# Start-up reordering of the gated FFN kernel: context scores, weight quantisation and the staging memory they use

A Trainium2 kernel in raw Bass, reviewed for correctness before it was run.

## The reference

~~~python
import numpy as np
import jax
import jax.numpy as jnp
def _softmax(x, axis=-1):
    return jax.nn.softmax(x, axis=axis)
def _gelu(x):
    return jax.nn.gelu(x, approximate=True)
def _silu(x):
    return jax.nn.silu(x)
def _sigmoid(x):
    return jax.nn.sigmoid(x)
def _layernorm(x, axis=-1, eps=1e-05):
    m = jnp.mean(x, axis=axis, keepdims=True)
    v = jnp.var(x, axis=axis, keepdims=True)
    return (x - m) / jnp.sqrt(v + eps)
def _scatter_add(tgt, idx, src, axis=0):
    return tgt.at[idx].add(src)
def _segment_sum(src, seg, n):
    return jax.ops.segment_sum(src, seg, n)
kernel_name = 'mk_flamingo_gated_d1_seqx_r4_f5d297'
def setup_inputs(seed: int=0):
    np.random.seed(seed)
    _w = jnp.asarray
    def _rec_inputs():
        import jax
        import jax.numpy as jnp
        _rk = jax.random.key(seed)
        x = 0.5 + 0.2887 * jax.random.normal(jax.random.fold_in(_rk, 1), (4, 512, 512), jnp.float32)
        _lenS = 512 - jax.random.randint(jax.random.fold_in(_rk, 7), (4,), 0, max(1, 512 // 4) + 1, jnp.int32)
        _lenS2 = 512 - jax.random.randint(jax.random.fold_in(_rk, 8), (4,), 0, max(1, 512 // 4) + 1, jnp.int32)
        _ctx_512P = jax.random.normal(jax.random.fold_in(_rk, 11), (4, 16, 128), jnp.float32)
        _ctx_512c = jax.random.dirichlet(jax.random.fold_in(_rk, 511), 0.3 * jnp.ones((16,), jnp.float32), (4, 512))
        _ctx_512t = jnp.einsum('bsk,bkd->bsd', _ctx_512c, _ctx_512P)
        _ctx_512t = _ctx_512t * jax.lax.rsqrt(jnp.mean(jnp.square(_ctx_512t)) + 1e-12) * 0.953939
        ctx_512 = 7.22013e-05 + 1.00017 * (_ctx_512t + 0.3 * jax.random.normal(jax.random.fold_in(_rk, 611), (4, 512, 128), jnp.float32))
        _g = jax.random.normal(jax.random.fold_in(_rk, 9001), (2, 1), jnp.float32)
        _g = jnp.sign(_g) * jnp.maximum(jnp.abs(_g), 1.0) + (_g == 0) * 1.0
        g_xattn = _g[0]
        g_ffn = _g[1]
        return (x, ctx_512, g_xattn, g_ffn)
    x, ctx_512, g_xattn, g_ffn = _rec_inputs()
    def _L0_xattn_setup():
        import jax, jax.numpy as jnp
        import numpy as np
        P_ASEM = 0.6
        key = jax.random.key(seed)
        k1, k2, k3 = jax.random.split(key, 3)
        B, N, D = (8, 512, 128)
        x = jax.random.normal(k1, (B, N, D), dtype=jnp.float32)
        adj = jax.random.uniform(k2, (B, N, N), dtype=jnp.float32)
        bound = 1.0 / np.sqrt(2 * D)
        W = jax.random.uniform(k3, (1, 2 * D), dtype=jnp.float32, minval=-bound, maxval=bound)
        b = jnp.zeros((1,), dtype=jnp.float32)
        return {'x': x, 'adj': adj, 'W': W, 'b': b}
    _L0_xattn_all = _L0_xattn_setup()
    _L0_xattn_in = {k: v for k, v in _L0_xattn_all.items() if k in ('W', 'b')}
    del _L0_xattn_all
    def _L0_ffn_setup():
        import jax, jax.numpy as jnp
        import numpy as np
        EPS = 1e-05
        def _rmsnorm(x, eps=1e-06):
            return x * jax.lax.rsqrt(jnp.mean(x * x, axis=-1, keepdims=True) + eps)
        def _act_quant(x):
            scale = 127.0 / jnp.clip(jnp.max(jnp.abs(x), axis=-1, keepdims=True), EPS)
            return jnp.clip(jnp.round(x * scale), -128, 127) / scale
        def _weight_quant(w):
            scale = 1.0 / jnp.clip(jnp.mean(jnp.abs(w)), EPS)
            return jnp.clip(jnp.round(w * scale), -1, 1) / scale
        def _ste(a, q):
            return a + jax.lax.stop_gradient(q - a)
        def _bitlinear(x, w):
            xn = _rmsnorm(x)
            xq = _ste(xn, _act_quant(xn))
            wq = _ste(w, _weight_quant(w))
            return jnp.einsum('bsd,hd->bsh', xq, wq)
        key = jax.random.key(seed)
        k_x, k1, k2, k3 = jax.random.split(key, 4)
        B, S, D, H = (4, 1024, 512, 1408)
        return {'x': jax.random.normal(k_x, (B, S, D), dtype=jnp.float32), 'w1': jax.random.normal(k1, (H, D), dtype=jnp.float32) * 0.02, 'w2': jax.random.normal(k2, (H, D), dtype=jnp.float32) * 0.02, 'w3': jax.random.normal(k3, (D, H), dtype=jnp.float32) * 0.02}
    _L0_ffn_all = _L0_ffn_setup()
    _L0_ffn_in = {k: v for k, v in _L0_ffn_all.items() if k in ('w1', 'w2', 'w3')}
    del _L0_ffn_all
    return {'x': x, 'ctx_512': ctx_512, 'g_xattn': g_xattn, 'g_ffn': g_ffn, 'L0_xattn_W': _L0_xattn_in['W'], 'L0_xattn_b': _L0_xattn_in['b'], 'L0_ffn_w1': _L0_ffn_in['w1'], 'L0_ffn_w2': _L0_ffn_in['w2'], 'L0_ffn_w3': _L0_ffn_in['w3']}
def reference(x, ctx_512, g_xattn, g_ffn, L0_xattn_W, L0_xattn_b, L0_ffn_w1, L0_ffn_w2, L0_ffn_w3):
    import jax
    import jax.numpy as jnp
    def _L0_xattn_ref(x, adj, W, b):
        import jax, jax.numpy as jnp
        import numpy as np
        P_ASEM = 0.6
        D = x.shape[-1]
        Wi = W[:, :D]
        Wj = W[:, D:]
        si = jnp.einsum('bnd,d->bn', x, Wi[0])
        sj = jnp.einsum('bnd,d->bn', x, Wj[0])
        xij = jax.nn.sigmoid(si[:, :, None] + sj[:, None, :] + b[0])
        return P_ASEM * xij + (1.0 - P_ASEM) * adj
    def _L0_ffn_ref(x, w1, w2, w3):
        import jax, jax.numpy as jnp
        import numpy as np
        EPS = 1e-05
        def _rmsnorm(x, eps=1e-06):
            return x * jax.lax.rsqrt(jnp.mean(x * x, axis=-1, keepdims=True) + eps)
        def _act_quant(x):
            scale = 127.0 / jnp.clip(jnp.max(jnp.abs(x), axis=-1, keepdims=True), EPS)
            return jnp.clip(jnp.round(x * scale), -128, 127) / scale
        def _weight_quant(w):
            scale = 1.0 / jnp.clip(jnp.mean(jnp.abs(w)), EPS)
            return jnp.clip(jnp.round(w * scale), -1, 1) / scale
        def _ste(a, q):
            return a + jax.lax.stop_gradient(q - a)
        def _bitlinear(x, w):
            xn = _rmsnorm(x)
            xq = _ste(xn, _act_quant(xn))
            wq = _ste(w, _weight_quant(w))
            return jnp.einsum('bsd,hd->bsh', xq, wq)
        gate = jax.nn.silu(_bitlinear(x, w1))
        up = _bitlinear(x, w2)
        return _bitlinear(gate * up, w3)
    x = x + jnp.tanh(g_xattn[0]) * _L0_xattn_ref(ctx_512, _layernorm(x, axis=-1), L0_xattn_W, L0_xattn_b)
    x = x + jnp.tanh(g_ffn[0]) * _L0_ffn_ref(_layernorm(x, axis=-1), L0_ffn_w1, L0_ffn_w2, L0_ffn_w3)
    return x
_drawn_inputs = setup_inputs
def setup_inputs(seed=0):
    import zlib
    import numpy as np
    out = dict(_drawn_inputs(seed))
    spreads = {}
    factors = {}
    for name, (base, spread) in spreads.items():
        noise = np.random.default_rng([zlib.crc32(name.encode()), seed]).standard_normal(out[name].shape)
        drawn = base * np.exp(spread * noise) if base else spread * noise
        out[name] = jnp.asarray(drawn.astype(out[name].dtype))
    for name, factor in factors.items():
        out[name] = (out[name] * factor).astype(out[name].dtype)
    return out
~~~

## The kernel before

This version passed the check below.

~~~python
from contextlib import ExitStack
import concourse.bass as bass
from concourse import mybir
ALU = mybir.AluOpType
ACT = mybir.ActivationFunctionType
F32 = mybir.dt.float32
F16 = mybir.dt.float16
AX_X = mybir.AxisListType.X
P = 128
BANK = 512
LN_EPS = 1e-5
RMS_EPS = 1e-6
QUANT_EPS = 1e-5
QMAX = 127.0
OFFSET = 1536.0
ROUND = float(2 ** 23 + 0x406600)
PRE = 3
XQ = 6
AHEAD = 3
def flamingo_gated_ffn(nc, x, ctx_in, g_xattn, g_ffn, W, b, w1, w2, w3, out):
    B, N, D = x.shape
    DC = ctx_in.shape[2]
    H = w1.shape[0]
    T = B * N // P
    TB = N // P
    KD = D // P
    KH = H // P
    CHUNKS = [(c, min(c + BANK, H)) for c in range(0, H, BANK)]
    NC = len(CHUNKS)
    WCOUNT = float(H * D)
    x_t = x.rearrange("b (t p) d -> (b t) p d", p=P)
    out_t = out.rearrange("b (t p) d -> (b t) p d", p=P)
    ctx_t = ctx_in.rearrange("b (t p) d -> b p t d", p=P)
    w_t = [w1.rearrange("(t p) d -> p t d", p=P), w2.rearrange("(t p) d -> p t d", p=P),
           w3.rearrange("(t p) h -> p t h", p=P)]
    W_ROWS = [KH, KH, KD]
    PIECES = [[(0, 3), (3, 6), (6, 9), (9, 11)], [(0, 3), (3, 6), (6, 9), (9, 11)],
              [(0, 1), (1, 2), (2, 3), (3, 4)]]
    NP = 4
    GROUPS = [(j, min(j + 2, KH)) for j in range(0, KH, 2)]
    NG = len(GROUPS)
    HALVES = [(0, 8), (8, KH)]
    es = ExitStack()
    with es:
        def sb(name, shape, dt=F32):
            return es.enter_context(nc.sbuf_tensor(name, shape, dt))
        def sem(name):
            return es.enter_context(nc.semaphore(name))
        ident16 = sb("ident16", [P, P], F16)
        ident32 = sb("ident32", [P, P])
        ones = sb("ones", [P, P])
        minus_half = sb("minus_half", [P, 1])
        w_cols = sb("w_cols", [P, 2])
        wj_wide = sb("wj_wide", [P, P])
        b_col = sb("b_col", [P, 1])
        g_cols = sb("g_cols", [P, 2])
        t_cols = sb("t_cols", [P, 2])
        t03 = sb("t03", [P, 1])
        t04 = sb("t04", [P, 2])
        sj_wide = sb("sj_wide", [P, B, N])
        si_half = sb("si_half", [P, T])
        x_ring = sb("x_ring", [P, 4, D])
        th_ring = sb("th_ring", [P, 2, D])
        x1_all = sb("x1_all", [P, T, D])
        xn_ring = sb("xn_ring", [P, 4, D])
        xqT = sb("xqT", [P, XQ, KD, P], F16)
        raw_room = sb("raw_room", [P, KH * D])
        raw2 = sb("raw2", [P, KH * D])
        raw3 = sb("raw3", [P, KH * D])
        h_ring = raw_room[:, 0:3 * H].rearrange("p (s h) -> p s h", s=3)
        hqT = raw_room[:, 3 * H:4 * H].bitcast(F16).rearrange("p (s k t) -> p s k t", s=2, k=KH)
        raw = [raw_room[:, :].rearrange("p (t d) -> p t d", d=D), raw2[:, :].rearrange("p (t d) -> p t d", d=D),
               raw3[:, :].rearrange("p (t h) -> p t h", h=H)]
        raw_low = [raw_room[:, :].bitcast(F16).rearrange("p (t d u) -> p t d u", d=D, u=2)[:, :, :, 0],
                   raw2[:, :].bitcast(F16).rearrange("p (t d u) -> p t d u", d=D, u=2)[:, :, :, 0],
                   raw3[:, :].bitcast(F16).rearrange("p (t h u) -> p t h u", h=H, u=2)[:, :, :, 0]]
        wT = [sb("w1T", [P, KD, H], F16), sb("w2T", [P, KD, H], F16), sb("w3T", [P, KH, D], F16)]
        g_ring = sb("g_ring", [P, 4 * H])
        gate = g_ring[:, :].rearrange("p (s h) -> p s h", s=4)
        ctx_sb = raw3[:, 0:T * DC].rearrange("p (t d) -> p t d", d=DC)
        ctxT = raw3[:, T * DC:T * DC + B * N].rearrange("p (b n) -> p b n", b=B)
        junk = sb("junk", [P, 2, 3 * D], F16)
        junk_x = sb("junk_x", [P, 2, D], F16)
        out_ring = sb("out_ring", [P, 2, D])
        bn = sb("bn", [P, T, 6])
        ln1 = sb("ln1", [P, T, 2])
        ln1_ve = sb("ln1_ve", [P, T])
        ln1_r = sb("ln1_r", [P, T])
        ln1_nu = sb("ln1_nu", [P, T])
        slope = sb("slope", [P, T])
        icept = sb("icept", [P, T])
        x1_sum = sb("x1_sum", [P, T])
        x1_sq = sb("x1_sq", [P, T])
        x1_ve = sb("x1_ve", [P, T])
        rnorm = sb("rnorm", [P, T])
        neg_mean = sb("neg_mean", [P, T])
        x_max = sb("x_max", [P, T])
        x_step = sb("x_step", [P, T])
        x_scale = sb("x_scale", [P, T])
        deq = sb("deq", [P, T, 2])
        h_sq = sb("h_sq", [P, T])
        h_max = sb("h_max", [P, T])
        h_ms = sb("h_ms", [P, T])
        h_r = sb("h_r", [P, T])
        h_floor = sb("h_floor", [P, T])
        h_step = sb("h_step", [P, T])
        h_scale = sb("h_scale", [P, T])
        h_norm_step = sb("h_norm_step", [P, T])
        h_deq = sb("h_deq", [P, T])
        w_abs = sb("w_abs", [P, 3, NP])
        w_tot = sb("w_tot", [P, 3])
        w_step = sb("w_step", [P, 3])
        w_neg = sb("w_neg", [P, 3])
        w_scale = sb("w_scale", [P, 3])
        w3_deq = sb("w3_deq", [P, 1])
        ps = [es.enter_context(nc.psum_tensor(f"ps{i}", [P, BANK], F32)) for i in range(8)]
        ps_gate, ps_up, ps_tr, ps_x, ps_y = ps[0:2], ps[2:4], ps[4:6], ps[6], ps[7]
        ps_tr16 = [t[:, :].bitcast(F16) for t in ps_tr]
        ps_x16 = ps_x[:, :].bitcast(F16)
        w_cols_in = sem("w_cols_in")
        small_in = sem("small_in")
        ctx_ld = [sem(f"ctx_ld{i}") for i in range(B)]
        x_in = [sem(f"x_in{i}") for i in range(4)]
        w_in = [[sem(f"w_in{w}_{i}") for i in range(NP)] for w in range(3)]
        consts = sem("consts")
        gates_th = sem("gates_th")
        smalls_v = sem("smalls_v")
        smalls_p = sem("smalls_p")
        wj_ready = sem("wj_ready")
        t_ready = sem("t_ready")
        ctxT_ps = sem("ctxT_ps")
        ctxT_sb = sem("ctxT_sb")
        sj_ps = sem("sj_ps")
        sj_sb = sem("sj_sb")
        si_ps = sem("si_ps")
        si_sb = sem("si_sb")
        w_abs_done = sem("w_abs_done")
        w_sum_ps = sem("w_sum_ps")
        w_scaled = sem("w_scaled")
        w_clip = sem("w_clip")
        w_q = sem("w_q")
        wT_ps = sem("wT_ps")
        wT_sb = sem("wT_sb")
        stats1 = sem("stats1")
        affine_done = sem("affine_done")
        slopes = sem("slopes")
        tanh_done = sem("tanh_done")
        x1_done = sem("x1_done")
        x1_sq_done = sem("x1_sq_done")
        xn_done = sem("xn_done")
        x_scaled = sem("x_scaled")
        xq_done = sem("xq_done")
        xT_ps = sem("xT_ps")
        xT_sb = sem("xT_sb")
        deq_done = sem("deq_done")
        gate_ps = sem("gate_ps")
        silu_done = sem("silu_done")
        up_ps = sem("up_ps")
        h_done = sem("h_done")
        h_sq_done = sem("h_sq_done")
        h_maxed = sem("h_maxed")
        h_floored = sem("h_floored")
        h_scaled = sem("h_scaled")
        hq_done = sem("hq_done")
        h_deq_done = sem("h_deq_done")
        hT_ps = sem("hT_ps")
        hT_sb = sem("hT_sb")
        y_ps = sem("y_ps")
        out_done = sem("out_done")
        out_st = [sem(f"out_st{i}") for i in range(2)]
        block = es.enter_context(nc.Block())
        @block.sync
        def _(sp):
            def load_x(i):
                if i >= 4:
                    sp.wait_ge(x1_done, i - 3)
                sp.dma_start(x_ring[:, i % 4, :], x_t[i]).then_inc(x_in[i % 4], 16)
            def load_w(w):
                for k, (lo, hi) in enumerate(PIECES[w]):
                    sp.dma_start(raw[w][:, lo:hi, :], w_t[w][:, lo:hi, :]).then_inc(w_in[w][k], 16)
            def load_ctx(n):
                sp.dma_start(ctx_sb[:, n * TB:(n + 1) * TB, :], ctx_t[n]).then_inc(ctx_ld[n], 16)
            w_halves = W.rearrange("o (a d) -> a d o", a=2)
            sp.dma_start(w_cols[:, 0:1], w_halves[0]).then_inc(w_cols_in, 16)
            sp.dma_start(w_cols[:, 1:2], w_halves[1]).then_inc(w_cols_in, 16)
            load_ctx(0)
            sp.dma_start(g_cols[:, 0:1], g_xattn.rearrange("(o a) -> o a", o=1).broadcast_to([P, 1])).then_inc(small_in, 16)
            sp.dma_start(g_cols[:, 1:2], g_ffn.rearrange("(o a) -> o a", o=1).broadcast_to([P, 1])).then_inc(small_in, 16)
            sp.dma_start(b_col[:, :], b.rearrange("(o a) -> o a", o=1).broadcast_to([P, 1])).then_inc(small_in, 16)
            load_x(0)
            load_x(1)
            load_w(0)
            load_x(2)
            load_x(3)
            for n in range(1, B):
                load_ctx(n)
            load_w(1)
            load_x(4)
            load_x(5)
            sp.wait_ge(si_ps, 2)
            load_w(2)
            load_x(6)
            load_x(7)
            for t in range(T + 2):
                if t + 8 < T:
                    load_x(t + 8)
                if t >= 2:
                    sp.wait_ge(out_done, t - 1)
                    sp.dma_start(out_t[t - 2], out_ring[:, t % 2, :]).then_inc(out_st[t % 2], 16)
            for s in range(2):
                sp.wait_ge(out_st[s], 16 * (T // 2))
        @block.gpsimd
        def _(pool):
            g = nc.gpsimd
            chain = [0]
            def link(ins):
                chain[0] += 1
                ins.then_inc(smalls_p, 1)
                pool.wait_ge(smalls_p, chain[0])
            g.memset(ones[:, :], 1.0).then_inc(consts, 1)
            link(g.memset(ident32[:, :], 0.0))
            g.affine_select(out=ident32[:, :], in_=ident32[:, :], compare_op=ALU.not_equal, fill=1.0,
                            base=0, pattern=[[-1, P]], channel_multiplier=1).then_inc(consts, 1)
            link(g.memset(ident16[:, :], 0.0))
            g.affine_select(out=ident16[:, :], in_=ident16[:, :], compare_op=ALU.not_equal, fill=1.0,
                            base=0, pattern=[[-1, P]], channel_multiplier=1).then_inc(consts, 1)
            link(g.memset(minus_half[:, :], -0.5))
            def slope_x(i):
                c = slice(i, i + 1)
                pool.wait_ge(stats1, i + 1)
                link(g.tensor_scalar(ln1_ve[:, c], ln1[:, c, 1], LN_EPS, None, ALU.add))
                link(g.tensor_tensor(ln1_r[:, c], ln1_ve[:, c], minus_half[:, :], ALU.pow))
                if i == 0:
                    pool.wait_ge(t_ready, 1)
                link(g.tensor_scalar(ln1_nu[:, c], ln1_r[:, c], t04[:, 1:2], None, ALU.mult))
                g.tensor_scalar(slope[:, c], ln1_r[:, c], t04[:, 0:1], 1.0, ALU.mult, ALU.add).then_inc(slopes, 1)
                g.tensor_scalar(icept[:, c], ln1[:, c, 0], ln1_nu[:, c], t03[:, 0:1], ALU.mult,
                                ALU.add).then_inc(slopes, 1)
            def normalise_x1(i):
                c = slice(i, i + 1)
                pool.wait_ge(x1_done, i + 1)
                g.tensor_scalar(neg_mean[:, c], x1_sum[:, c], -1.0 / D, None, ALU.mult)
                pool.wait_ge(x1_sq_done, i + 1)
                link(g.tensor_scalar(x1_ve[:, c], x1_sq[:, c], (1.0 + RMS_EPS) / D ** 3, RMS_EPS * LN_EPS, ALU.mult, ALU.add))
                link(g.tensor_tensor(rnorm[:, c], x1_ve[:, c], minus_half[:, :], ALU.pow))
                if i >= 4:
                    pool.wait_ge(xT_ps, i - 3)
                g.tensor_scalar(xn_ring[:, i % 4, :], x1_all[:, i, :], neg_mean[:, c], rnorm[:, c],
                                ALU.add, ALU.mult).then_inc(xn_done, 1)
            def round_x(i):
                pool.wait_ge(x_scaled, i + 1)
                xs = xn_ring[:, i % 4, :]
                g.tensor_scalar(xs, xs, x_scale[:, i:i + 1], ROUND, ALU.mult, ALU.add).then_inc(xq_done, 1)
            def round_w(w):
                for n, (lo, hi) in enumerate(GROUPS if w < 2 else PIECES[w]):
                    pool.wait_ge(w_clip, w * NG + n + 1)
                    r = raw[w][:, lo:hi, :]
                    g.tensor_scalar(r, r, w_scale[:, w:w + 1], ROUND, ALU.mult, ALU.add).then_inc(w_q, 1)
            def floor_h(t):
                c = slice(t, t + 1)
                pool.wait_ge(h_sq_done, t + 1)
                link(g.tensor_scalar(h_ms[:, c], h_sq[:, c], 1.0 / H, RMS_EPS, ALU.mult, ALU.add))
                link(g.tensor_tensor(h_r[:, c], h_ms[:, c], minus_half[:, :], ALU.pow))
                g.tensor_scalar(h_floor[:, c], h_ms[:, c], h_r[:, c], QUANT_EPS / QMAX, ALU.mult,
                                ALU.mult).then_inc(h_floored, 1)
            def round_h(t):
                c = slice(t, t + 1)
                pool.wait_ge(h_scaled, t + 1)
                r = h_ring[:, t % 3, :]
                g.tensor_scalar(r, r, h_scale[:, c], ROUND, ALU.mult, ALU.add).then_inc(hq_done, 1)
                if t == 0:
                    pool.wait_ge(w_scaled, 3)
                g.tensor_scalar(h_deq[:, c], h_step[:, c], h_r[:, c], w3_deq[:, 0:1], ALU.mult,
                                ALU.mult).then_inc(h_deq_done, 1)
            for i in (0, 1):
                slope_x(i)
            for i in (0, 1):
                normalise_x1(i)
            for i in (0, 1):
                round_x(i)
            round_w(0)
            for i in (2, 3):
                slope_x(i)
            for i in (2, 3):
                normalise_x1(i)
            for i in (2, 3):
                round_x(i)
            slope_x(4)
            round_w(1)
            normalise_x1(4)
            slope_x(5)
            round_w(2)
            for t in range(T + 1):
                if t >= 1:
                    round_h(t - 1)
                if t + 4 < T:
                    round_x(t + 4)
                if t + 5 < T:
                    normalise_x1(t + 5)
                if t + 6 < T:
                    slope_x(t + 6)
                if t < T:
                    floor_h(t)
        @block.scalar
        def _(act):
            s = nc.scalar
            def evac_ctx(n):
                act.wait_ge(ctxT_ps, n + 1)
                s.activation(ctxT[:, n, :], ps_up[0][:, :], ACT.Copy).then_inc(ctxT_sb, 1)
                act.wait_ge(sj_ps, n + 1)
                s.activation(sj_wide[:, n, :], ps_up[1][:, :], ACT.Copy).then_inc(sj_sb, 1)
            def sum_w(w):
                for k, (lo, hi) in enumerate(PIECES[w]):
                    n = w * NP + k
                    if n >= 2:
                        act.wait_ge(w_abs_done, n - 1)
                    act.wait_ge(w_in[w][k], 16)
                    v = raw[w][:, lo:hi, :]
                    j = junk[:, n % 2, 0:(hi - lo) * v.shape[2]].rearrange("p (t d) -> p t d", t=hi - lo)
                    s.activation(j, v, ACT.Abs, accum_out=w_abs[:, w, k:k + 1]).then_inc(w_abs_done, 1)
            def evac_w(w):
                for n, (lo, hi) in enumerate(GROUPS):
                    k = w * NG + n
                    act.wait_ge(wT_ps, k + 1)
                    m = hi - lo
                    if w < 2:
                        dst = wT[w][:, :, lo * P:hi * P]
                        src = ps_tr16[k % 2][:, 0:m * KD * P].rearrange("p (k c) -> p k c", k=KD)
                    else:
                        dst = wT[2][:, lo:hi, :]
                        src = ps_tr16[k % 2][:, 0:m * D].rearrange("p (k c) -> p k c", k=m)
                    s.activation(dst, src, ACT.Copy, bias=-OFFSET).then_inc(wT_sb, 1)
            def score(i):
                if i >= 2:
                    act.wait_ge(x1_done, i - 1)
                if i % TB == 0:
                    act.wait_ge(sj_sb, i // TB + 1)
                if i == 0 or i == TB:
                    act.wait_ge(si_sb, i // TB + 1)
                s.activation(th_ring[:, i % 2, :], sj_wide[:, i // TB, :], ACT.Tanh, bias=si_half[:, i:i + 1],
                             scale=0.5).then_inc(tanh_done, 1)
            def affine_x(i):
                act.wait_ge(slopes, 2 * i + 2)
                xs = x_ring[:, i % 4, :]
                s.activation(xs, xs, ACT.Identity, bias=icept[:, i:i + 1], scale=slope[:, i:i + 1]).then_inc(affine_done, 1)
            def deviations(i):
                act.wait_ge(x1_done, i + 1)
                if i >= 2:
                    act.wait_ge(x1_sq_done, i - 1)
                s.activation(junk_x[:, i % 2, :], x1_all[:, i, :], ACT.Square, bias=x1_sum[:, i:i + 1],
                             scale=-float(D), accum_out=x1_sq[:, i:i + 1]).then_inc(x1_sq_done, 1)
            def evac_x(i):
                if i >= XQ:
                    act.wait_ge(up_ps, NC * (i - XQ + 1))
                act.wait_ge(xT_ps, i + 1)
                s.activation(xqT[:, i % XQ, :, :], ps_x16[:, 0:D].rearrange("p (k c) -> p k c", k=KD), ACT.Copy,
                             bias=-OFFSET).then_inc(xT_sb, 1)
            def silu(i, c):
                n = NC * i + c
                lo, hi = CHUNKS[c]
                if c == 0:
                    act.wait_ge(deq_done, min(i + 1, PRE) if i < PRE else i + 2)
                if i >= 4:
                    act.wait_ge(h_done, n - 4 * NC + 1)
                act.wait_ge(gate_ps, n + 1)
                s.activation(gate[:, i % 4, lo:hi], ps_gate[n % 2][:, 0:hi - lo], ACT.Silu,
                             scale=deq[:, i, 0:1]).then_inc(silu_done, 1)
            def square(t):
                act.wait_ge(h_done, NC * (t + 1))
                if t >= 2:
                    act.wait_ge(h_sq_done, t - 1)
                else:
                    act.wait_ge(w_abs_done, 3 * NP)
                s.activation(junk[:, t % 2, 0:H], h_ring[:, t % 3, :], ACT.Square,
                             accum_out=h_sq[:, t:t + 1]).then_inc(h_sq_done, 1)
            def evac_h(t):
                for m, (lo, hi) in enumerate(HALVES):
                    act.wait_ge(hT_ps, 2 * t + m + 1)
                    if m == 0 and t >= 2:
                        act.wait_ge(y_ps, t - 1)
                    s.activation(hqT[:, t % 2, lo:hi, :],
                                 ps_tr16[m][:, 0:(hi - lo) * P].rearrange("p (k c) -> p k c", k=hi - lo), ACT.Copy,
                                 bias=-OFFSET).then_inc(hT_sb, 1)
            act.wait_ge(consts, 1)
            s.activation(junk_x[:, 1, 0:1], ones[:, 0:1], ACT.Silu).then_inc(gates_th, 1)
            act.wait_ge(small_in, 48)
            act.wait_ge(gates_th, 1)
            s.activation(t_cols[:, :], g_cols[:, :], ACT.Tanh).then_inc(gates_th, 1)
            evac_ctx(0)
            score(0)
            score(1)
            affine_x(0)
            affine_x(1)
            deviations(0)
            deviations(1)
            sum_w(0)
            evac_x(0)
            evac_x(1)
            score(2)
            score(3)
            evac_w(0)
            affine_x(2)
            affine_x(3)
            for c in range(NC):
                silu(0, c)
            deviations(2)
            deviations(3)
            for c in range(NC):
                silu(1, c)
            sum_w(1)
            evac_ctx(1)
            evac_ctx(2)
            evac_ctx(3)
            evac_x(2)
            evac_x(3)
            for c in range(NC):
                silu(2, c)
            score(4)
            affine_x(4)
            evac_w(1)
            deviations(4)
            sum_w(2)
            score(5)
            for t in range(T):
                if t + 5 < T:
                    affine_x(t + 5)
                if t + AHEAD < T:
                    silu(t + AHEAD, 0)
                if t + 5 < T:
                    deviations(t + 5)
                if t + AHEAD < T:
                    silu(t + AHEAD, 1)
                if t >= 1:
                    evac_h(t - 1)
                if t + AHEAD < T:
                    silu(t + AHEAD, 2)
                square(t)
                if t + 4 < T:
                    evac_x(t + 4)
                if t + 6 < T:
                    score(t + 6)
                if t == 0:
                    evac_w(2)
            evac_h(T - 1)
        @block.vector
        def _(dve):
            v = nc.vector
            chain = [0]
            def link(ins):
                chain[0] += 1
                ins.then_inc(smalls_v, 1)
                dve.wait_ge(smalls_v, chain[0])
            def stats_x(i):
                dve.wait_ge(x_in[i % 4], 16 * (i // 4 + 1))
                link(v.bn_stats(bn[:, i, :], x_ring[:, i % 4, :]))
                v.bn_aggr(ln1[:, i, :], bn[:, i, :]).then_inc(stats1, 1)
            def make_x1(i):
                dve.wait_ge(affine_done, i + 1)
                dve.wait_ge(tanh_done, i + 1)
                v.scalar_tensor_tensor(out=x1_all[:, i, :], in0=th_ring[:, i % 2, :], scalar=t03[:, 0:1],
                                       in1=x_ring[:, i % 4, :], op0=ALU.mult, op1=ALU.add,
                                       accum_out=x1_sum[:, i:i + 1]).then_inc(x1_done, 1)
            def scale_x(i):
                c = slice(i, i + 1)
                dve.wait_ge(xn_done, i + 1)
                link(v.tensor_reduce(out=x_max[:, c], in_=xn_ring[:, i % 4, :], axis=AX_X, op=ALU.max,
                                     apply_absolute_value=True))
                link(v.tensor_scalar(x_step[:, c], x_max[:, c], 1.0 / QMAX, QUANT_EPS / QMAX, ALU.mult, ALU.max))
                v.reciprocal(x_scale[:, c], x_step[:, c]).then_inc(x_scaled, 1)
            def scale_w(w):
                dve.wait_ge(w_sum_ps, w + 1)
                link(v.reduce_sum(w_tot[:, w:w + 1], ps_y[:, w * NP:(w + 1) * NP], AX_X))
                link(v.tensor_scalar(w_step[:, w:w + 1], w_tot[:, w:w + 1], 1.0 / WCOUNT, QUANT_EPS, ALU.mult, ALU.max))
                if w == 2:
                    v.tensor_scalar(w3_deq[:, 0:1], w_step[:, 2:3], t_cols[:, 1:2], None, ALU.mult)
                v.reciprocal(w_scale[:, w:w + 1], w_step[:, w:w + 1])
                v.tensor_scalar(w_neg[:, w:w + 1], w_step[:, w:w + 1], -1.0, None, ALU.mult).then_inc(w_scaled, 1)
                dve.wait_ge(w_scaled, w + 1)
            def clip_w(w):
                for lo, hi in (GROUPS if w < 2 else PIECES[w]):
                    r = raw[w][:, lo:hi, :]
                    v.tensor_scalar(r, r, w_step[:, w:w + 1], w_neg[:, w:w + 1], ALU.min, ALU.max).then_inc(w_clip, 1)
            def dequant(i, lo, hi):
                v.tensor_scalar(deq[:, i, lo:hi], w_step[:, lo:hi], x_step[:, i:i + 1], None, ALU.mult).then_inc(deq_done, 1)
            def hidden(t, c):
                n = NC * t + c
                lo, hi = CHUNKS[c]
                if c == 0 and t >= 3:
                    dve.wait_ge(hT_ps, 2 * (t - 2))
                if c == 0:
                    dve.wait_ge(deq_done, max(t + 2, PRE + 1))
                dve.wait_ge(silu_done, n + 1)
                dve.wait_ge(up_ps, n + 1)
                v.scalar_tensor_tensor(out=h_ring[:, t % 3, lo:hi], in0=ps_up[n % 2][:, 0:hi - lo],
                                       scalar=deq[:, t, 1:2], in1=gate[:, t % 4, lo:hi], op0=ALU.mult,
                                       op1=ALU.mult).then_inc(h_done, 1)
            def max_h(t):
                c = slice(t, t + 1)
                dve.wait_ge(h_done, NC * (t + 1))
                v.tensor_reduce(out=h_max[:, c], in_=h_ring[:, t % 3, :], axis=AX_X, op=ALU.max,
                                apply_absolute_value=True).then_inc(h_maxed, 1)
            def scale_h(t):
                c = slice(t, t + 1)
                dve.wait_ge(h_maxed, t + 1)
                dve.wait_ge(h_floored, t + 1)
                link(v.tensor_scalar(h_step[:, c], h_max[:, c], 1.0 / QMAX, h_floor[:, c], ALU.mult, ALU.max))
                v.reciprocal(h_scale[:, c], h_step[:, c]).then_inc(h_scaled, 1)
            def finish(t):
                if t >= 2:
                    dve.wait_ge(out_st[t % 2], 16 * (t // 2))
                dve.wait_ge(h_deq_done, t + 1)
                dve.wait_ge(y_ps, t + 1)
                v.scalar_tensor_tensor(out=out_ring[:, t % 2, :], in0=ps_y[:, :], scalar=h_deq[:, t:t + 1],
                                       in1=x1_all[:, t, :], op0=ALU.mult, op1=ALU.add).then_inc(out_done, 1)
            dve.wait_ge(consts, 1)
            dve.wait_ge(w_cols_in, 32)
            v.tensor_scalar(wj_wide[:, :], ones[:, :], w_cols[:, 1:2], None, ALU.mult).then_inc(wj_ready, 1)
            dve.wait_ge(gates_th, 2)
            v.tensor_scalar(t03[:, :], t_cols[:, 0:1], 0.3, None, ALU.mult)
            v.tensor_scalar(t04[:, 0:1], t_cols[:, 0:1], 0.4, None, ALU.mult)
            v.tensor_scalar(t04[:, 1:2], t_cols[:, 0:1], -0.4, None, ALU.mult).then_inc(t_ready, 1)
            dve.wait_ge(t_ready, 1)
            stats_x(0)
            stats_x(1)
            dve.wait_ge(si_ps, 1)
            v.tensor_scalar(si_half[:, 0:TB], ps_y[:, 64:64 + TB], b_col[:, 0:1], 0.5, ALU.add, ALU.mult).then_inc(si_sb, 1)
            make_x1(0)
            make_x1(1)
            scale_x(0)
            scale_x(1)
            scale_w(0)
            clip_w(0)
            stats_x(2)
            stats_x(3)
            dve.wait_ge(x_scaled, 2)
            dequant(0, 0, 1)
            dequant(1, 0, 1)
            make_x1(2)
            make_x1(3)
            dve.wait_ge(si_ps, 2)
            v.tensor_scalar(si_half[:, TB:T], ps_y[:, 64 + TB:64 + T], b_col[:, 0:1], 0.5, ALU.add,
                            ALU.mult).then_inc(si_sb, 1)
            scale_x(2)
            scale_x(3)
            dve.wait_ge(x_scaled, 4)
            dequant(2, 0, 1)
            stats_x(4)
            scale_w(1)
            clip_w(1)
            v.tensor_scalar(deq[:, 0:PRE, 1], x_step[:, 0:PRE], w_step[:, 1:2], None, ALU.mult).then_inc(deq_done, 1)
            dequant(3, 0, 2)
            make_x1(4)
            stats_x(5)
            scale_x(4)
            dve.wait_ge(x_scaled, 5)
            dequant(4, 0, 2)
            scale_w(2)
            clip_w(2)
            for t in range(T):
                if t + 5 < T:
                    make_x1(t + 5)
                hidden(t, 0)
                if t + 6 < T:
                    stats_x(t + 6)
                hidden(t, 1)
                if t + 5 < T:
                    scale_x(t + 5)
                hidden(t, 2)
                if t + 5 < T:
                    dequant(t + 5, 0, 2)
                max_h(t)
                if t >= 1:
                    finish(t - 1)
                scale_h(t)
            finish(T - 1)
        @block.tensor
        def _(pe):
            m = nc.tensor
            def cross_scores(n):
                pe.wait_ge(ctx_ld[n], 16)
                if n >= 1:
                    pe.wait_ge(ctxT_sb, n)
                for k in range(TB):
                    last = m.transpose(ps_up[0][:, k * P:(k + 1) * P], ctx_sb[:, n * TB + k, :], ident32[:, :])
                last.then_inc(ctxT_ps, 1)
                pe.wait_ge(ctxT_sb, n + 1)
                if n >= 1:
                    pe.wait_ge(sj_sb, n)
                m.matmul(ps_up[1][:, :], wj_wide[:, :], ctxT[:, n, :], start=True, stop=True).then_inc(sj_ps, 1)
                for i in range(n * TB, (n + 1) * TB):
                    last = m.matmul(ps_y[:, 64 + i:65 + i], ctxT[:, n, (i % TB) * P:(i % TB + 1) * P],
                                    w_cols[:, 0:1], start=True, stop=True)
                return last
            def sum_w(w):
                pe.wait_ge(w_abs_done, NP * (w + 1))
                pe.wait_ge(si_sb, min(w + 1, 2))
                if w >= 1:
                    pe.wait_ge(w_scaled, w)
                m.matmul(ps_y[:, w * NP:(w + 1) * NP], ones[:, :], w_abs[:, w, :], start=True,
                         stop=True).then_inc(w_sum_ps, 1)
            def transpose_w(w):
                for n, (lo, hi) in enumerate(GROUPS):
                    k = w * NG + n
                    if k >= 2:
                        pe.wait_ge(wT_sb, k - 1)
                    pe.wait_ge(w_q, k + 1 if w < 2 else 2 * NG + NP)
                    at = 0
                    if w < 2:
                        blocks = [(t, d) for d in range(KD) for t in range(lo, hi)]
                    else:
                        blocks = [(t, j) for j in range(lo, hi) for t in range(KD)]
                    for t, d in blocks:
                        last = m.transpose(ps_tr16[k % 2][:, at:at + P], raw_low[w][:, t, d * P:(d + 1) * P], ident16[:, :])
                        at += P
                    last.then_inc(wT_ps, 1)
            xn_low = xn_ring[:, :, :].bitcast(F16).rearrange("p s (d u) -> p s d u", u=2)[:, :, :, 0]
            h_low = raw_room[:, 0:3 * H].bitcast(F16).rearrange("p (s h u) -> p s h u", s=3, u=2)[:, :, :, 0]
            def transpose_x(i):
                if i >= 1:
                    pe.wait_ge(xT_sb, i)
                pe.wait_ge(xq_done, i + 1)
                for k in range(KD):
                    last = m.transpose(ps_x16[:, k * P:(k + 1) * P], xn_low[:, i % 4, k * P:(k + 1) * P], ident16[:, :])
                last.then_inc(xT_ps, 1)
            def product(i, c, w, bank, free, done):
                n = NC * i + c
                lo, hi = CHUNKS[c]
                if n >= 2:
                    pe.wait_ge(free, n - 1)
                for k in range(KD):
                    last = m.matmul(bank[n % 2][:, 0:hi - lo], xqT[:, i % XQ, k, :], wT[w][:, k, lo:hi],
                                    start=(k == 0), stop=(k == KD - 1))
                last.then_inc(done, 1)
            def gate_product(i, c):
                if c == 0:
                    pe.wait_ge(xT_sb, i + 1)
                product(i, c, 0, ps_gate, silu_done, gate_ps)
            def up_product(i, c):
                product(i, c, 1, ps_up, h_done, up_ps)
            def transpose_h(t):
                pe.wait_ge(hq_done, t + 1)
                for n, (lo, hi) in enumerate(HALVES):
                    if t >= 1:
                        pe.wait_ge(hT_sb, 2 * t - 1 + n)
                    for k in range(lo, hi):
                        last = m.transpose(ps_tr16[n][:, (k - lo) * P:(k - lo + 1) * P],
                                           h_low[:, t % 3, k * P:(k + 1) * P], ident16[:, :])
                    last.then_inc(hT_ps, 1)
            def last_product(t):
                if t >= 1:
                    pe.wait_ge(out_done, t)
                for k in range(KH):
                    if k in (0, 8):
                        pe.wait_ge(hT_sb, 2 * t + 1 + k // 8)
                    last = m.matmul(ps_y[:, :], hqT[:, t % 2, k, :], wT[2][:, k, :], start=(k == 0), stop=(k == KH - 1))
                last.then_inc(y_ps, 1)
            pe.wait_ge(consts, 3)
            pe.wait_ge(wj_ready, 1)
            cross_scores(0).then_inc(si_ps, 1)
            transpose_x(0)
            transpose_x(1)
            sum_w(0)
            transpose_w(0)
            pe.wait_ge(wT_sb, NG)
            for i in (0, 1):
                for c in range(NC):
                    gate_product(i, c)
            pe.wait_ge(w_scaled, 1)
            for n in range(1, B):
                last = cross_scores(n)
            last.then_inc(si_ps, 1)
            transpose_x(2)
            transpose_x(3)
            for c in range(NC):
                gate_product(2, c)
            sum_w(1)
            transpose_w(1)
            sum_w(2)
            pe.wait_ge(wT_sb, 2 * NG)
            for t in range(T):
                for c in range(NC):
                    if c == 2 and t >= 1:
                        transpose_h(t - 1)
                    if t + AHEAD < T:
                        gate_product(t + AHEAD, c)
                    up_product(t, c)
                if t + 4 < T:
                    transpose_x(t + 4)
                if t == 0:
                    pe.wait_ge(w_scaled, 3)
                    transpose_w(2)
                    pe.wait_ge(wT_sb, 3 * NG)
                else:
                    last_product(t - 1)
            transpose_h(T - 1)
            last_product(T - 1)
_INS = ['x', 'ctx_512', 'g_xattn', 'g_ffn', 'L0_xattn_W', 'L0_xattn_b', 'L0_ffn_w1', 'L0_ffn_w2', 'L0_ffn_w3']
_OUTS = [((4, 512, 512), 'float32')]
def kernel(**inputs):
    import numpy as _np
    import concourse.bacc as _bacc
    from concourse import mybir as _mybir
    from concourse.bass_utils import run_bass_kernel_spmd as _run
    nc = _bacc.Bacc("TRN2", target_bir_lowering=False, num_devices=1)
    arrays, args = {}, []
    for name in _INS:
        a = _np.ascontiguousarray(inputs[name])
        arrays[f"in_{name}_dram"] = a
        args.append(nc.dram_tensor(f"in_{name}_dram", a.shape, _mybir.dt.from_np(a.dtype), kind="ExternalInput").ap())
    for i, (shape, dtype) in enumerate(_OUTS):
        dt = _mybir.dt.from_np(_np.dtype(dtype))
        args.append(nc.dram_tensor(f"out_{i}_dram", shape, dt, kind="ExternalOutput").ap())
    flamingo_gated_ffn(nc, *args)
    r = _run(nc, [arrays], core_ids=[0])
    return r.results[0]["out_0_dram"]
~~~

## The change

The change shortens the prologue. The context and its transpose are staged in the upper half of `x1_all`, so the third weight can load without waiting for the scores. VectorE takes over the PSUM evacuation of the scores through `scores_out`, and it rounds two of the six row groups of w1 and w2 to relieve GpSimd. Score batches, weight transposes, gate products and weight sums are then interleaved, so that each engine starts useful work earlier.

~~~diff
--- before.py
+++ after.py
@@ -38,8 +38,10 @@
               [(0, 1), (1, 2), (2, 3), (3, 4)]]
     NP = 4
     GROUPS = [(j, min(j + 2, KH)) for j in range(0, KH, 2)]
     NG = len(GROUPS)
+    DVE_GROUPS = [3, 5]
+    POOL_GROUPS = [n for n in range(NG) if n not in DVE_GROUPS]
     HALVES = [(0, 8), (8, KH)]
     es = ExitStack()
     with es:
         def sb(name, shape, dt=F32):
@@ -76,10 +78,12 @@
                    raw3[:, :].bitcast(F16).rearrange("p (t h u) -> p t h u", h=H, u=2)[:, :, :, 0]]
         wT = [sb("w1T", [P, KD, H], F16), sb("w2T", [P, KD, H], F16), sb("w3T", [P, KH, D], F16)]
         g_ring = sb("g_ring", [P, 4 * H])
         gate = g_ring[:, :].rearrange("p (s h) -> p s h", s=4)
-        ctx_sb = raw3[:, 0:T * DC].rearrange("p (t d) -> p t d", d=DC)
-        ctxT = raw3[:, T * DC:T * DC + B * N].rearrange("p (b n) -> p b n", b=B)
+        x1_rows = x1_all[:, :, :].rearrange("p t d -> p (t d)")
+        CTX_AT = T * D - T * DC - B * N
+        ctx_sb = x1_rows[:, CTX_AT:CTX_AT + T * DC].rearrange("p (t d) -> p t d", d=DC)
+        ctxT = x1_rows[:, CTX_AT + T * DC:T * D].rearrange("p (b n) -> p b n", b=B)
         junk = sb("junk", [P, 2, 3 * D], F16)
         junk_x = sb("junk_x", [P, 2, D], F16)
         out_ring = sb("out_ring", [P, 2, D])
         bn = sb("bn", [P, T, 6])
@@ -137,9 +141,10 @@
         w_abs_done = sem("w_abs_done")
         w_sum_ps = sem("w_sum_ps")
         w_scaled = sem("w_scaled")
         w_clip = sem("w_clip")
-        w_q = sem("w_q")
+        w_q_pool = sem("w_q_pool")
+        w_q_dve = sem("w_q_dve")
         wT_ps = sem("wT_ps")
         wT_sb = sem("wT_sb")
         stats1 = sem("stats1")
         affine_done = sem("affine_done")
@@ -188,17 +193,17 @@
             sp.dma_start(g_cols[:, 1:2], g_ffn.rearrange("(o a) -> o a", o=1).broadcast_to([P, 1])).then_inc(small_in, 16)
             sp.dma_start(b_col[:, :], b.rearrange("(o a) -> o a", o=1).broadcast_to([P, 1])).then_inc(small_in, 16)
             load_x(0)
             load_x(1)
-            load_w(0)
+            load_ctx(1)
             load_x(2)
             load_x(3)
-            for n in range(1, B):
-                load_ctx(n)
+            load_w(0)
+            load_ctx(2)
+            load_ctx(3)
             load_w(1)
             load_x(4)
             load_x(5)
-            sp.wait_ge(si_ps, 2)
             load_w(2)
             load_x(6)
             load_x(7)
             for t in range(T + 2):
@@ -252,11 +257,13 @@
                 xs = xn_ring[:, i % 4, :]
                 g.tensor_scalar(xs, xs, x_scale[:, i:i + 1], ROUND, ALU.mult, ALU.add).then_inc(xq_done, 1)
             def round_w(w):
                 for n, (lo, hi) in enumerate(GROUPS if w < 2 else PIECES[w]):
+                    if w < 2 and n in DVE_GROUPS:
+                        continue
                     pool.wait_ge(w_clip, w * NG + n + 1)
                     r = raw[w][:, lo:hi, :]
-                    g.tensor_scalar(r, r, w_scale[:, w:w + 1], ROUND, ALU.mult, ALU.add).then_inc(w_q, 1)
+                    g.tensor_scalar(r, r, w_scale[:, w:w + 1], ROUND, ALU.mult, ALU.add).then_inc(w_q_pool, 1)
             def floor_h(t):
                 c = slice(t, t + 1)
                 pool.wait_ge(h_sq_done, t + 1)
                 link(g.tensor_scalar(h_ms[:, c], h_sq[:, c], 1.0 / H, RMS_EPS, ALU.mult, ALU.add))
@@ -271,21 +278,21 @@
                 if t == 0:
                     pool.wait_ge(w_scaled, 3)
                 g.tensor_scalar(h_deq[:, c], h_step[:, c], h_r[:, c], w3_deq[:, 0:1], ALU.mult,
                                 ALU.mult).then_inc(h_deq_done, 1)
-            for i in (0, 1):
-                slope_x(i)
-            for i in (0, 1):
-                normalise_x1(i)
-            for i in (0, 1):
-                round_x(i)
+            slope_x(0)
+            slope_x(1)
+            normalise_x1(0)
+            normalise_x1(1)
+            slope_x(2)
+            round_x(0)
+            round_x(1)
+            slope_x(3)
             round_w(0)
-            for i in (2, 3):
-                slope_x(i)
-            for i in (2, 3):
-                normalise_x1(i)
-            for i in (2, 3):
-                round_x(i)
+            normalise_x1(2)
+            normalise_x1(3)
+            round_x(2)
+            round_x(3)
             slope_x(4)
             round_w(1)
             normalise_x1(4)
             slope_x(5)
@@ -303,24 +310,21 @@
                     floor_h(t)
         @block.scalar
         def _(act):
             s = nc.scalar
-            def evac_ctx(n):
-                act.wait_ge(ctxT_ps, n + 1)
-                s.activation(ctxT[:, n, :], ps_up[0][:, :], ACT.Copy).then_inc(ctxT_sb, 1)
-                act.wait_ge(sj_ps, n + 1)
-                s.activation(sj_wide[:, n, :], ps_up[1][:, :], ACT.Copy).then_inc(sj_sb, 1)
-            def sum_w(w):
-                for k, (lo, hi) in enumerate(PIECES[w]):
+            def sum_w(w, ks):
+                for k in ks:
+                    lo, hi = PIECES[w][k]
                     n = w * NP + k
                     if n >= 2:
                         act.wait_ge(w_abs_done, n - 1)
                     act.wait_ge(w_in[w][k], 16)
                     v = raw[w][:, lo:hi, :]
                     j = junk[:, n % 2, 0:(hi - lo) * v.shape[2]].rearrange("p (t d) -> p t d", t=hi - lo)
                     s.activation(j, v, ACT.Abs, accum_out=w_abs[:, w, k:k + 1]).then_inc(w_abs_done, 1)
-            def evac_w(w):
-                for n, (lo, hi) in enumerate(GROUPS):
+            def evac_w(w, ns):
+                for n in ns:
+                    lo, hi = GROUPS[n]
                     k = w * NG + n
                     act.wait_ge(wT_ps, k + 1)
                     m = hi - lo
                     if w < 2:
@@ -334,9 +338,8 @@
                 if i >= 2:
                     act.wait_ge(x1_done, i - 1)
                 if i % TB == 0:
                     act.wait_ge(sj_sb, i // TB + 1)
-                if i == 0 or i == TB:
                     act.wait_ge(si_sb, i // TB + 1)
                 s.activation(th_ring[:, i % 2, :], sj_wide[:, i // TB, :], ACT.Tanh, bias=si_half[:, i:i + 1],
                              scale=0.5).then_inc(tanh_done, 1)
             def affine_x(i):
@@ -385,42 +388,46 @@
             s.activation(junk_x[:, 1, 0:1], ones[:, 0:1], ACT.Silu).then_inc(gates_th, 1)
             act.wait_ge(small_in, 48)
             act.wait_ge(gates_th, 1)
             s.activation(t_cols[:, :], g_cols[:, :], ACT.Tanh).then_inc(gates_th, 1)
-            evac_ctx(0)
             score(0)
             score(1)
             affine_x(0)
             affine_x(1)
             deviations(0)
             deviations(1)
-            sum_w(0)
+            sum_w(0, range(NP))
             evac_x(0)
             evac_x(1)
             score(2)
             score(3)
-            evac_w(0)
             affine_x(2)
             affine_x(3)
-            for c in range(NC):
-                silu(0, c)
+            evac_w(0, range(3))
+            silu(0, 0)
+            evac_w(0, range(3, 5))
+            silu(0, 1)
+            evac_w(0, range(5, NG))
+            silu(0, 2)
             deviations(2)
             deviations(3)
-            for c in range(NC):
-                silu(1, c)
-            sum_w(1)
-            evac_ctx(1)
-            evac_ctx(2)
-            evac_ctx(3)
+            silu(1, 0)
+            sum_w(1, (0,))
+            silu(1, 1)
+            sum_w(1, (1,))
+            silu(1, 2)
             evac_x(2)
+            silu(2, 0)
+            sum_w(1, (2,))
+            silu(2, 1)
+            sum_w(1, (3,))
+            silu(2, 2)
             evac_x(3)
-            for c in range(NC):
-                silu(2, c)
             score(4)
             affine_x(4)
-            evac_w(1)
+            evac_w(1, range(NG))
             deviations(4)
-            sum_w(2)
+            sum_w(2, range(NP))
             score(5)
             for t in range(T):
                 if t + 5 < T:
                     affine_x(t + 5)
@@ -439,9 +446,9 @@
                     evac_x(t + 4)
                 if t + 6 < T:
                     score(t + 6)
                 if t == 0:
-                    evac_w(2)
+                    evac_w(2, range(NG))
             evac_h(T - 1)
         @block.vector
         def _(dve):
             v = nc.vector
@@ -476,11 +483,22 @@
                 v.reciprocal(w_scale[:, w:w + 1], w_step[:, w:w + 1])
                 v.tensor_scalar(w_neg[:, w:w + 1], w_step[:, w:w + 1], -1.0, None, ALU.mult).then_inc(w_scaled, 1)
                 dve.wait_ge(w_scaled, w + 1)
             def clip_w(w):
-                for lo, hi in (GROUPS if w < 2 else PIECES[w]):
+                for n, (lo, hi) in enumerate(GROUPS if w < 2 else PIECES[w]):
                     r = raw[w][:, lo:hi, :]
                     v.tensor_scalar(r, r, w_step[:, w:w + 1], w_neg[:, w:w + 1], ALU.min, ALU.max).then_inc(w_clip, 1)
+                    if w < 2 and n in DVE_GROUPS:
+                        dve.wait_ge(w_clip, w * NG + n + 1)
+                        v.tensor_scalar(r, r, w_scale[:, w:w + 1], ROUND, ALU.mult, ALU.add).then_inc(w_q_dve, 1)
+            def scores_out(n):
+                dve.wait_ge(ctxT_ps, n + 1)
+                v.tensor_copy(ctxT[:, n, :], ps_up[0][:, :]).then_inc(ctxT_sb, 1)
+                dve.wait_ge(sj_ps, n + 1)
+                v.tensor_copy(sj_wide[:, n, :], ps_up[1][:, :]).then_inc(sj_sb, 1)
+                dve.wait_ge(si_ps, n + 1)
+                v.tensor_scalar(si_half[:, n * TB:(n + 1) * TB], ps_y[:, 64 + n * TB:64 + (n + 1) * TB], b_col[:, 0:1],
+                                0.5, ALU.add, ALU.mult).then_inc(si_sb, 1)
             def dequant(i, lo, hi):
                 v.tensor_scalar(deq[:, i, lo:hi], w_step[:, lo:hi], x_step[:, i:i + 1], None, ALU.mult).then_inc(deq_done, 1)
             def hidden(t, c):
                 n = NC * t + c
@@ -521,30 +539,30 @@
             v.tensor_scalar(t04[:, 1:2], t_cols[:, 0:1], -0.4, None, ALU.mult).then_inc(t_ready, 1)
             dve.wait_ge(t_ready, 1)
             stats_x(0)
             stats_x(1)
-            dve.wait_ge(si_ps, 1)
-            v.tensor_scalar(si_half[:, 0:TB], ps_y[:, 64:64 + TB], b_col[:, 0:1], 0.5, ALU.add, ALU.mult).then_inc(si_sb, 1)
+            dve.wait_ge(small_in, 48)
+            scores_out(0)
+            stats_x(2)
             make_x1(0)
             make_x1(1)
+            scores_out(1)
             scale_x(0)
             scale_x(1)
+            stats_x(3)
             scale_w(0)
             clip_w(0)
-            stats_x(2)
-            stats_x(3)
             dve.wait_ge(x_scaled, 2)
             dequant(0, 0, 1)
             dequant(1, 0, 1)
             make_x1(2)
             make_x1(3)
-            dve.wait_ge(si_ps, 2)
-            v.tensor_scalar(si_half[:, TB:T], ps_y[:, 64 + TB:64 + T], b_col[:, 0:1], 0.5, ALU.add,
-                            ALU.mult).then_inc(si_sb, 1)
+            scores_out(2)
             scale_x(2)
             scale_x(3)
             dve.wait_ge(x_scaled, 4)
             dequant(2, 0, 1)
+            scores_out(3)
             stats_x(4)
             scale_w(1)
             clip_w(1)
             v.tensor_scalar(deq[:, 0:PRE, 1], x_step[:, 0:PRE], w_step[:, 1:2], None, ALU.mult).then_inc(deq_done, 1)
@@ -575,9 +593,9 @@
             finish(T - 1)
         @block.tensor
         def _(pe):
             m = nc.tensor
-            def cross_scores(n):
+            def cross_scores(n, sums):
                 pe.wait_ge(ctx_ld[n], 16)
                 if n >= 1:
                     pe.wait_ge(ctxT_sb, n)
                 for k in range(TB):
@@ -586,25 +604,35 @@
                 pe.wait_ge(ctxT_sb, n + 1)
                 if n >= 1:
                     pe.wait_ge(sj_sb, n)
                 m.matmul(ps_up[1][:, :], wj_wide[:, :], ctxT[:, n, :], start=True, stop=True).then_inc(sj_ps, 1)
+                if n >= 1:
+                    pe.wait_ge(si_sb, n)
+                if sums:
+                    pe.wait_ge(w_scaled, sums)
                 for i in range(n * TB, (n + 1) * TB):
                     last = m.matmul(ps_y[:, 64 + i:65 + i], ctxT[:, n, (i % TB) * P:(i % TB + 1) * P],
                                     w_cols[:, 0:1], start=True, stop=True)
-                return last
-            def sum_w(w):
+                last.then_inc(si_ps, 1)
+            def sum_w(w, scores):
                 pe.wait_ge(w_abs_done, NP * (w + 1))
-                pe.wait_ge(si_sb, min(w + 1, 2))
+                pe.wait_ge(si_sb, scores)
                 if w >= 1:
                     pe.wait_ge(w_scaled, w)
                 m.matmul(ps_y[:, w * NP:(w + 1) * NP], ones[:, :], w_abs[:, w, :], start=True,
                          stop=True).then_inc(w_sum_ps, 1)
-            def transpose_w(w):
-                for n, (lo, hi) in enumerate(GROUPS):
+            def transpose_w(w, ns):
+                for n in ns:
+                    lo, hi = GROUPS[n]
                     k = w * NG + n
                     if k >= 2:
                         pe.wait_ge(wT_sb, k - 1)
-                    pe.wait_ge(w_q, k + 1 if w < 2 else 2 * NG + NP)
+                    if w == 2:
+                        pe.wait_ge(w_q_pool, 2 * len(POOL_GROUPS) + NP)
+                    elif n in DVE_GROUPS:
+                        pe.wait_ge(w_q_dve, w * len(DVE_GROUPS) + DVE_GROUPS.index(n) + 1)
+                    else:
+                        pe.wait_ge(w_q_pool, w * len(POOL_GROUPS) + POOL_GROUPS.index(n) + 1)
                     at = 0
                     if w < 2:
                         blocks = [(t, d) for d in range(KD) for t in range(lo, hi)]
                     else:
@@ -655,28 +683,33 @@
                     last = m.matmul(ps_y[:, :], hqT[:, t % 2, k, :], wT[2][:, k, :], start=(k == 0), stop=(k == KH - 1))
                 last.then_inc(y_ps, 1)
             pe.wait_ge(consts, 3)
             pe.wait_ge(wj_ready, 1)
-            cross_scores(0).then_inc(si_ps, 1)
+            cross_scores(0, 0)
+            cross_scores(1, 0)
+            sum_w(0, 2)
             transpose_x(0)
             transpose_x(1)
-            sum_w(0)
-            transpose_w(0)
+            transpose_w(0, range(3))
+            pe.wait_ge(wT_sb, 2)
+            gate_product(0, 0)
+            transpose_w(0, range(3, 5))
+            pe.wait_ge(wT_sb, 4)
+            gate_product(0, 1)
+            transpose_w(0, range(5, NG))
             pe.wait_ge(wT_sb, NG)
-            for i in (0, 1):
-                for c in range(NC):
-                    gate_product(i, c)
-            pe.wait_ge(w_scaled, 1)
-            for n in range(1, B):
-                last = cross_scores(n)
-            last.then_inc(si_ps, 1)
+            gate_product(0, 2)
+            for c in range(NC):
+                gate_product(1, c)
+            cross_scores(2, 1)
             transpose_x(2)
-            transpose_x(3)
             for c in range(NC):
                 gate_product(2, c)
-            sum_w(1)
-            transpose_w(1)
-            sum_w(2)
+            cross_scores(3, 1)
+            transpose_x(3)
+            sum_w(1, 4)
+            transpose_w(1, range(NG))
+            sum_w(2, 4)
             pe.wait_ge(wT_sb, 2 * NG)
             for t in range(T):
                 for c in range(NC):
                     if c == 2 and t >= 1:
@@ -687,9 +720,9 @@
                 if t + 4 < T:
                     transpose_x(t + 4)
                 if t == 0:
                     pe.wait_ge(w_scaled, 3)
-                    transpose_w(2)
+                    transpose_w(2, range(NG))
                     pe.wait_ge(wT_sb, 3 * NG)
                 else:
                     last_product(t - 1)
             transpose_h(T - 1)
~~~

## The check

The check is the build for the chip, then a run in the instruction-level simulator with its race detector on. The run must end, and the outputs must be finite and agree with the reference within bounds. The ways it can end:

A. it passes
B. a data race: two accesses to the same memory (SBUF, PSUM or DRAM) that nothing orders, a PSUM bank conflict among them
C. a semaphore race: a wait that different increments can meet, or an increment or clear that is not ordered with a wait and can change what the wait sees
D. deadlock or hang: instructions wait on each other for ever, whether the build finds the cycle, the simulator stops, or the run times out
E. NaN or inf turns up in an output or on the way
F. wrong values: finite, but they differ from the reference by more than the check allows
G. a read of memory that was never written or still holds another tile's data, or an access out of bounds
H. the build refuses the kernel: no space, an operand or instruction that the hardware rules do not allow, or a check of the builder such as low-precision accumulation
I. the chip stops the program with an error

## The review, before the run

**Staging memory.** `CTX_AT` = 8192 − 2048 − 2048 = 4096. `ctx_sb` therefore covers `x1_all` tiles 8–11 and `ctxT` covers tiles 12–15.
- The first overwrite is `make_x1(8)`, at t = 3 on VectorE. It follows `scores_out(3)`, which waits for `ctxT_ps` 4 and `si_ps` 4.
- Those waits cover TensorE's last reads of both areas, and the context DMAs through `pe.wait_ge(ctx_ld[n], 16)`.
- `raw3` now holds only w3, so dropping `sp.wait_ge(si_ps, 2)` is sound.

**PSUM `ps_up`.** TensorE overwrites bank 0 only after `ctxT_sb` n, and bank 1 only after `sj_sb` n.
- `product` has no wait at n = 0 and 1, so the first `up_product` calls need the last evacuations finished.
- `ctxT_sb` 4 is waited for inside `cross_scores(3, 1)`.
- TensorE never waits for `sj_sb` 4 directly. However, `sum_w(1, 4)` waits for `si_sb` 4, which a later VectorE instruction raises. The passing version already relied on this in-order completion, as with `t03` and `t_ready`.

**PSUM `ps_y`.** Every TensorE write follows VectorE's previous read of the bank:
- scores 1 wait for `si_sb` 1;
- `sum_w(0, 2)` waits for `si_sb` 2;
- scores 2 and 3 wait for `si_sb` n and `w_scaled` 1;
- `sum_w(1, 4)` waits for `si_sb` 4 and `w_scaled` 1;
- `sum_w(2, 4)` waits for `w_scaled` 2;
- `last_product` comes after `w_scaled` 3.

Each `start=True` clears written-bits but not data, and nothing accumulates across these columns.

**Rounding counts.**
- `w_clip` still rises 6 + 6 + 4. GpSimd waits for 1, 2, 3, 5, then 7, 8, 9, 11, then 13–16.
- VectorE waits for its own clips at 4, 6, 10 and 12 before rounding in place.
- `w_q_pool` reaches 4, 8 and 12, and the w3 transpose waits for 2·4 + 4 = 12. `w_q_dve` reaches 2 and 4.
- Each semaphore has one incrementing engine. A shared counter would have been ambiguous, and the split avoids that.
- VectorE's `w_scale` is covered by `dve.wait_ge(w_scaled, w + 1)`. The magic-number addition is fp32 on either engine.

**Partial w1 use.** Gate chunk 0 needs columns 0–511, groups 0–1, and waits for `wT_sb` 2. Chunk 1 needs groups 2–3 and waits for 4. Chunk 2 needs groups 4–5 and waits for 6. `ps_tr` reuse still waits for `wT_sb` k − 1.

**Deadlock trace.**
- `scores_out(0)` needs only context 0. `make_x1(0)` and `make_x1(1)` then need slopes 0 and 1, which GpSimd issues first. `slope_x(2)` and `slope_x(3)` need `stats_x(2)` and `stats_x(3)`, which VectorE reaches without needing them.
- ScalarE runs `evac_w(0, range(3))`, `silu(0, 0)`, groups 3–4, `silu(0, 1)`, group 5, `silu(0, 2)`. This matches TensorE's order.
- `scores_out(2)` is the deepest cycle candidate. It needs TensorE past `gate_product(1, 2)`, hence `silu_done` 4, hence `silu(1, 0)`. Before that, ScalarE's `deviations(3)` needs `x1_done` 4, and `silu(1, 0)` needs `deq_done` 2. VectorE has supplied both before `scores_out(2)`.
- `silu(2, 0)` needs `dequant(2, 0, 1)`, which precedes `scores_out(3)`. TensorE's `gate_product(2, 2)` needs only `silu_done` 7, so scores 3 are reached.
- `sum_w(1, 4)` needs `w_abs_done` 8, supplied before `silu(2, 2)`.

**Other checks.**
- `score` waits for `sj_sb` and `si_sb` together at i = 0, 4, 8 and 12, matching the four-column `si_half` writes.
- `b_col` is covered by the new `small_in` 48 wait.
- The rings `x_ring`, `th_ring`, `xn_ring` and `junk` keep their reuse waits.
- `h_ring` over w1's raw bytes is still ordered by `up_ps`.
- SBUF size is unchanged, and no new instruction form breaks an operand rule.

Least trusted place: the first reuse of `ps_up[1]`, which rests on `si_sb` standing in for `sj_sb`. It closes.

A 90%, B 4%, C 1%, D 2%, E 0.5%, F 1%, G 0.5%, H 0.8%, I 0.2%.
Forecast: A.

## The result

The version passed the check.

## Why

The kernel holds because every region that changed hands has either a direct wait or an earlier instruction on the signalling engine. The run shown is one pass. The slips below are worked out from the code and were not run.

**Staging in `x1_all`.** `CTX_AT` is 4096, so context batch n lies on tile 8 + n and its transpose on tile 12 + n. Apart from the staged transposes themselves, VectorE first writes those tiles with `make_x1(8)`, on trip t = 3. By then `scores_out(3)` has passed `dve.wait_ge(si_ps, n + 1)`, which follows TensorE's last read of both areas. Had the area begun at tile 0, `make_x1(1)` would write batch 1's context before `scores_out(1)`, with nothing ordering it after the transposes.

**Bank `ps_y`.** Scores and weight sums use different columns of one bank, but a bank conflict does not depend on columns. `sum_w(0, 2)` now follows `cross_scores(1, 0)`, so it must wait until VectorE has read both score batches. The old expression `min(w + 1, 2)` would have waited for only one. The matmul's other condition, `w_abs_done`, comes from ScalarE and does not imply `scores_out(1)`, so the write could have met VectorE's read. For the same reason, `sum_w(1, 4)` needs its 4.

**Rounding by two engines.** GpSimd raises `w_q_pool` four times for each of w1 and w2 and four times for w3. VectorE raises `w_q_dve` twice for each of w1 and w2. TensorE's last `w_q_pool` wait is 2·4 + 4 = 12. With one shared counter, VectorE's rounding of group 3 could have satisfied the wait meant for group 2 while GpSimd was still behind. VectorE's in-place second pass has its own `dve.wait_ge(w_clip, w * NG + n + 1)`. The Trainium skill, "VectorE: DVE Perf Modes", says the pipeline drain alone does not make such a read safe.

**Early gate products.** A group is 256 columns, the last one 128. Chunk 0 needs two groups, chunk 1 four and chunk 2 all six, matching `wT_sb` 2, 4 and `NG`.

**Progress.** TensorE reaches `cross_scores(2, 1)` after `gate_product(1, 2)`, which needs `silu_done` 4, raised by `silu(1, 0)`. ScalarE places `deviations(3)` before that, and it needs `x1_done` 4. VectorE runs `make_x1(2)` and `make_x1(3)` before `scores_out(2)`, so the chain is open. Swapping those on VectorE would close a cycle. Likewise `dequant(2, 0, 1)` must precede `scores_out(3)`, because `gate_product(2, 2)` needs `silu(2, 0)`.

Some waits are redundant given VectorE's order. `ctxT_sb` n + 1 already follows `sj_sb` n and `si_sb` n, and `w_scaled` 1 is implied by the w1 transposes' waits.

No run leaves a wait out, so the evidence does not show which waits the check needs. It also gives no times, so whether the prologue became shorter is open.

## On a chip

A simulator pass leaves open whether the later VectorE increments, such as `si_sb` standing for the copy that raised `sj_sb`, cover every earlier access on silicon. The Trainium skill, "PSUM — Partial Sum Buffer", calls VectorE's queue strict FIFO and ties engine-attached updates to completion, and it describes two engines on one bank and quadrant at the same time as a hardware error. No chip run of this kernel is shown.

## The review in hindsight

The forecast was right. The deciding step was the trace of "the deepest cycle candidate", which followed `scores_out(2)` through `silu_done` 4 and `deviations(3)` back to VectorE's own earlier `make_x1` calls. The `ps_y` list was as important, because it checked the new `si_sb` values one by one against the new order of calls.

The place given the least trust was better protected than the review said. It wrote that reuse of `ps_up[1]` "rests on `si_sb` standing in for `sj_sb`". Before the first `up_product`, TensorE also passes `w_q_dve` 3 and 4 and `w_scaled` 2, all raised by VectorE after `scores_out(3)`. These rest on the same engine order, so the reasoning stands, but it is not a single thread.

The `ps_y` list names the waits without saying which are redundant, so it does not show that the argument given to the first two `sum_w` calls is what carries the safety there.

## What to carry to other kernels

When calls are reordered across engines, recompute every wait value against the new order, because a value derived from a call's index can go stale even if the helper is unchanged. When work on one buffer is split between two engines, give each its own counter and recount every wait. When staging borrows a buffer used later, find the later use's first write to any of those bytes and the wait that puts it after the staging's last reader. For each evacuation moved to another engine, trace what that engine must already have done for the producer to arrive.
